# A change to a kernel

A Trainium2 kernel in raw Bass. Each change is traced through the code before it is run; then its result is given, and at the end why.

## The inputs

From the reference program:

~~~python
kernel_name = 'mk_gnn_ffn_d1_gnn_r32_c3d6ba'
~~~

The reference program's inputs, by name, type and shape:

~~~text
x: float32 [3125, 256]
src: int32 [53125]
dst: int32 [53125]
edge_attr_64: float32 [53125, 64]
node_vec1: float32 [3125, 1]
L0_gnn_W_self: float32 [256, 256]
L0_gnn_W_func: float32 [256, 256]
L0_gnn_W_att: float32 [1, 576]
L0_ffn_router_w: float32 [8, 256]
L0_ffn_w1: float32 [8, 682, 256]
L0_ffn_w2: float32 [8, 256, 682]
L0_ffn_w3: float32 [8, 682, 256]
~~~

## The kernel

This version passes the check below. Parts that the changes do not touch are left out, as marked.

~~~python
from contextlib import ExitStack
import concourse.bass as bass
from concourse import mybir
P = 128
N, C, EDGES, EF = 3125, 256, 53125, 64
E, H = 8, 682
TILES = -(-N // P)
NP = TILES * P
G = 512
KG = G // P
LOADS = 8
GROUPS = -(-EDGES // (LOADS * G)) * LOADS
RING = 4
PAIRS = GROUPS * TILES
PAD_DST = TILES * P
AHEAD = 12
BATCH = 4
BC = BATCH * KG
# ... lines 19 to 24 stand in the diff
W_LOADS = GROUPS // W_GROUPS
PARTS = ((0, 16), (16, 40), (40, 72), (72, GROUPS))
PART_AT = (0, 0, 9, 20)
# ... lines 28 to 32 left out
ZR = C + 2
TR = C + E
# ... lines 35 to 41 left out
HALF_P = P // 2
HPAD = NH * P
W1_AT, W3_AT, W2_AT = 0, KC * H, 2 * KC * H
# ... lines 45 to 56 stand in the diff
PEEL = 3
SP_PEEL = 4
S2 = 2 * TILES
RE = TILES * E
LATE = max(S2 * SLOTS + H + 2 * HPAD + NH * P + 2 * C, KC * NP)
# ... lines 62 to 65 left out
assert SLOTS % RING == 0 and GROUPS % 2 == 0 and SETTLED % BATCH == 0
def build(nc, x, src, src_batch, dst, dst_by_edge, dst_ends, mark_rows, wt, w_func, w_func_t, w_self_t, att_nodes, att_edge,
          router, experts, out):
    fp32, i32, bf16, fp32r = mybir.dt.float32, mybir.dt.int32, mybir.dt.bfloat16, mybir.dt.float32r
    ALU, ACT, AX = mybir.AluOpType, mybir.ActivationFunctionType, mybir.AxisListType
    ztab = nc.dram_tensor("ztab", [NP, ZR], fp32, kind="Internal").ap()
    marks_tab = nc.dram_tensor("marks_tab", [2, QE + 2, P], fp32, kind="Internal").ap()
    ttab = nc.dram_tensor("ttab", [NP, TR], fp32, kind="Internal").ap()
    with ExitStack() as ctx:
        def sb(name, shape, dt=fp32):
            return ctx.enter_context(nc.sbuf_tensor(name, shape, dt))
        def sem(name):
            return ctx.enter_context(nc.semaphore(name))
        with nc.sbuf_tensor("early", [P, 5, WE], fp32) as early:
            pass
        split_w = sb("split_w", [P, 4 * WE], fp32r)
        operands = sb("operands", [P, WE], fp32r)
        W = sb("W", [P, RAW, WE])
        acc = sb("acc", [P, (TILES + 1) * ZR])
        late = sb("late", [P, LATE])
        ident = sb("ident", [P, P])
        iota_row = sb("iota_row", [P, P])
        before = sb("before", [P, P])
        ones = sb("ones", [P, 2 * P])
        zero_rows = sb("zero_rows", [P, C])
        wself_sb = sb("wself_sb", [P, KC, C])
        router_sb = sb("router_sb", [P, KC, E])
        wfunc_sb = sb("wfunc_sb", [P, KC, C])
        mirror = sb("mirror", [P, P])
        edge_sb = sb("edge_sb", [P, 2 * QE])
        att_n = sb("att_n", [P, KC, 2])
        node_id = sb("node_id", [P, TILES])
        valid = sb("valid", [P, TILES])
        thr = sb("thr", [P, TILES])
        scal = sb("scal", [P, TILES * 3])
        den_col = sb("den_col", [P, TILES])
        eps = sb("eps", [P, 1])
        inv_den = sb("inv_den", [P, TILES])
        has_edge = sb("has_edge", [P, TILES])
        no_edge = sb("no_edge", [P, TILES])
        logits = sb("logits", [P, TILES * E])
        first_of = sb("first_of", [1, 2, GROUPS], i32)
        flag = sb("flag", [1, 1], i32)
# ... lines 109 to 115 stand in the diff
            n = 1
            for d in shape:
                n *= d
            words = n if dt != bf16 else n // 2
            v = region[:, at:at + words]
            if dt != fp32:
                v = v.bitcast(dt)
            if len(shape) == 2:
                v = v.rearrange("p (a b) -> p a b", b=shape[1])
            return v, at + words
        edge_score = edge_sb[:, 0:QE]
        dst_rel = edge_sb[:, QE:2 * QE]
# ... lines 128 to 133 left out
        src_here, o = carve(ef, o, [AHEAD // BATCH, BC], i32)
# ... lines 135 to 141 left out
        prob, o = carve(ef, o, [AHEAD * KG])
# ... lines 143 to 145 left out
        q_step, o = carve(ef, o, [RING, KG])
        bias, o = carve(ef, o, [2, 3])
        corr, o = carve(ef, o, [RING])
        small, o = carve(ef, o, [RING, 4])
        src_in, o = carve(ef, o, [LOADS, KG], i32)
        assert o <= 5 * WE
        x_all, o = carve(ef, 0, [TILES, C])
        dst_int, o = carve(ef, o, [3, QE], i32)
        broken, o = carve(ef, o, [QE])
        first_at, o = carve(ef, o, [GROUPS], i32)
        row_int, o = carve(ef, o, [4, G], i32)
# ... lines 157 to 160 left out
        first_i, o = carve(ef, o, [GROUPS], i32)
# ... lines 162 to 166 left out
        io_i, o = carve(ef, o, [P], i32)
        io_t, o = carve(ef, o, [TILES], i32)
        io_n, o = carve(ef, o, [TILES], i32)
# ... lines 170 to 184 left out
        s2_row, o = carve(W[:, 2, :], 0, [NP])
        marks_ab, o = carve(W[:, 2, :], o, [2, 4 * P])
        assert o <= WE
        wf_nat, o = carve(W[:, 2, :], 0, [KC, C])
        Wf = W[:, :, :].rearrange("p e w -> p (e w)")
        vec_in, o = carve(Wf, 0, [W_RING, W_GROUPS // 2 * G])
# ... lines 191 to 197 stand in the diff
        run_marks = [marks_ab[:, 0, :], marks_ab[:, 1, :], marks_c]
        xg_words = xg[:, :, :].rearrange("p a b -> p (a b)")
        att_pad, o = carve(xg_words, 0, [2 * GROUPS])
        score_rows, o = carve(xg_words, o, [G])
        assert o <= RING * TR
        hnT, o = carve(late, 0, [KC, NP])
        assert o <= LATE
        mask, o = carve(Wf, 0, [2, G])
        score, o = carve(Wf, o, [2, G])
        e_hi, o = carve(Wf, o, [2, G])
        e_lo, o = carve(Wf, o, [2, G])
        prob_n, o = carve(Wf, o, [2, G])
        probT, o = carve(Wf, o, [2, G])
        dst_in, o = carve(Wf, o, [LOADS * G], i32)
        assert o <= RAW * WE
        ohr, o = carve(acc, 0, [S2, P], bf16)
        oht, o = carve(acc, o, [S2, SLOTS], bf16)
        iota_b, o = carve(acc, o, [P], bf16)
        slots_f, o = carve(acc, o, [S2])
        slots_i, o = carve(acc, o, [S2], i32)
        st_i, o = carve(acc, o, [S2], i32)
        sr_i, o = carve(acc, o, [S2], i32)
# ... lines 220 to 224 left out
        io_slot, o = carve(acc, o, [SLOTS], i32)
        slot_no, o = carve(acc, o, [SLOTS])
        slot_b, o = carve(acc, o, [SLOTS], bf16)
        tok, o = carve(acc, o, [SLOTS])
        unused, o = carve(acc, o, [SLOTS])
        row_f, o = carve(acc, o, [SLOTS])
        exp_cmp, o = carve(acc, o, [SLOTS, E - 1])
        exp_f, o = carve(acc, o, [SLOTS])
        split_f, o = carve(acc, o, [SLOTS])
        behind_f, o = carve(acc, o, [SLOTS])
        p_plus1, o = carve(acc, o, [1])
        dump_p, o = carve(acc, o, [1])
        io_p, o = carve(acc, o, [1], i32)
        exp_neg, o = carve(acc, o, [E])
        io_e, o = carve(acc, o, [E], i32)
        assert o <= TILES * ZR
        moving, behind = carve(late, 0, [S2, 2 * SLOTS], bf16)
# ... lines 242 to 344 left out
        slots_ready = sem("slots_ready")
        experts_in = [sem(f"experts_in{k}") for k in range(RAW)]
        raw_in = sem("raw_in")
# ... lines 348 to 354 stand in the diff
        xT_lo_ready = sem("xT_lo_ready")
        up_a_psum = sem("up_a_psum")
        up_b_psum = sem("up_b_psum")
# ... lines 358 to 366 left out
        y_ready = sem("y_ready")
        y_added = sem("y_added")
        passed = {str(eng.engine): sem(f"passed{n}") for n, eng in enumerate((nc.vector, nc.gpsimd))}
        with ExitStack() as way:
            def way_sem(name):
                return way.enter_context(nc.semaphore(name))
# ... lines 373 to 384 left out
            top_ready = way_sem("top_ready")
            below_ready = way_sem("below_ready")
            prob_ready = way_sem("prob_ready")
# ... lines 388 to 393 stand in the diff
            run_marks_in = [way_sem(f"run_marks_in{k}") for k in range(AHEAD // BATCH)]
        with ExitStack() as way:
            def way_sem(name):
                return way.enter_context(nc.semaphore(name))
# ... lines 398 to 418 left out
        def run(eng, total, ring, peel, stages):
            def turn(r, k):
                for lag, stage in stages:
                    q, kk = divmod(k - lag, ring)
                    t = r * ring + (k - lag)
                    if isinstance(t, int) and not 0 <= t < total:
                        continue
                    stage(t, kk, r + q)
            rounds, rest = divmod(total, ring)
            for r in range(peel):
                for k in range(ring):
                    turn(r, k)
            if peel < rounds:
                with eng.Fori(peel, rounds) as r:
                    for k in range(ring):
                        turn(r, k)
            for k in range(rest + max(lag for lag, _ in stages)):
                turn(rounds + k // ring, k % ring)
        def at_least(t, n):
            return not isinstance(t, int) or t >= n
        def held(eng):
            eng.sem_inc(passed[str(eng.engine)], 1)
        def cols(t, n, width=None):
            return bass.ds(t * n, n if width is None else width)
# ... lines 443 to 446 left out
        def node(s):
            return node_id[:, bass.ds(s // GROUPS, 1)]
        def terms(s):
            return scal[:, bass.ds(s // GROUPS * 3, 3)]
        def old_max(s):
            return scal[:, bass.ds(s // GROUPS * 3 + 2, 1)]
        def raw(e, piece):
            a, b = PIECES[piece]
            return Wf[:, bass.ds((e % RAW) * WE + a, b - a)]
        def split(e, part, piece):
            a, b = PIECES[piece]
            return split_w[:, bass.ds((e % 2) * (2 * WE) + (part * WE + a), b - a)]
        def split_hi(eng, e):
            for piece in range(2):
                nc.scalar.activation(split(e, 0, piece), raw(e, piece), ACT.Copy).then_inc(hi_split, 1)
        def split_lo(eng, v, e, piece):
            eng.wait_ge(hi_split, 2 * e + (1 + piece))
            if not isinstance(e, int):
                eng.wait_ge(lo_split[piece], e)
                held(eng)
            v.tensor_tensor(split(e, 1, piece), raw(e, piece), split(e, 0, piece).bitcast(fp32), ALU.subtract)\
                .then_inc(lo_split[piece], 1)
        def at_new_expert(eng, t, work):
            if isinstance(t, int) and t == 0:
                return
            e = eng.value_load(split_next[0:1, bass.ds(t, 1)], min_val=0, max_val=E - 1)
            with eng.If(e > 0):
                eng.wait_ge(y_psum, t)
                work(e)
        def once(eng, value):
            return value if isinstance(value, int) else eng.snap(value)
        def branch(eng, in_order, general):
            eng.wait_ge(way_ready, 1)
            bad_at = eng.value_load(flag[0:1, 0:1], min_val=0, max_val=1)
            with eng.If(bad_at == 0):
                in_order()
            with eng.Else():
                general()
        def batch(k, r):
            return r * (AHEAD // BATCH) + k // BATCH
# ... lines 487 to 497 left out
        def window(eng, t):
            return eng.value_load(first_of[0:1, 0, bass.ds(t, 1)], min_val=0, max_val=NP - WIN)
        def tile_at(eng, t):
            return eng.value_load(first_of[0:1, 1, bass.ds(t, 1)], min_val=0, max_val=(TILES - 1) * ZR)
        @block.sync
        def _(sp):
# ... lines 504 to 507 left out
            for n, (t, m) in enumerate(X_LOADS):
# ... lines 509 to 511 left out
                if n == 2:
                    sp.dma_start(dst_int, dst_by_edge).then_inc(dst_in_now, 16)
# ... lines 514 to 518 left out
            def src_of(k, b):
                sp.dma_start(src_here[:, k, :], src_batch[bass.ds(b, 1), :, :].rearrange("b p k -> p (b k)"))\
# ... lines 521 to 552 left out
            def expert_load(e):
                sp.dma_start(W[:, e, :], experts[e, :, :]).then_inc(experts_in[e % RAW], 16)
            def node_load(j, k, r):
# ... lines 556 to 559 left out
                sp.dma_start(x_in[:, k, :], x[cols(j, P), :]).then_inc(x_loaded[k], 16)
                sp.dma_start(hn_in[:, k, :], ztab[cols(j, P), 0:C]).then_inc(x_loaded[k], 16)
                sp.dma_start(hnT_in[:, k, :].rearrange("p (c n) -> p c n", n=P), hnT[:, :, cols(j, P)]).then_inc(x_loaded[k], 16)
            def in_order():
# ... lines 564 to 579 left out
                def marks_load(t, k, r):
                    if k % BATCH:
                        return
                    b = batch(k, r)
# ... lines 584 to 586 left out
                    for i, (of, lo) in enumerate(((0, 0), (0, 1), (1, 2), (1, 1))):
                        sp.dma_start(run_marks[slot][0:BC, i * P:(i + 1) * P],
                                     marks_tab[of, bass.ds(b * BC + lo, BC), :]).then_inc(run_marks_in[slot], 16)
                run(sp, GROUPS, AHEAD, SP_PEEL, [(0, src_load), (0, vectors_later), (0, marks_load),
                                                 (SETTLED + 13, tiled(node_load))])
                sp.wait_ge(stream_over, 1)
                for e in range(len(EXPERTS_AFTER), RAW):
                    expert_load(e)
            def general():
                later_vectors(W_LOADS)
                sp.wait_ge(edge_score_ready, len(PARTS))
                def load(n, k, r):
# ... lines 599 to 601 left out
                    sp.dma_start(src_in[:, k, :], src[bass.ds(g, 1), :, :].rearrange("g p k -> p (g k)"))\
# ... lines 603 to 605 left out
                    sp.dma_start(dst_in[:, k * G:(k + 1) * G], dst[bass.ds(g, 1), :].to_broadcast([P, G]))\
# ... lines 607 to 610 left out
                run(sp, PAIRS, LOADS, 2, [(0, load), (2, loaded)])
                sp.wait_ge(stream_over, 1)
                run(sp, TILES, NODE_RING, TILES // NODE_RING, [(0, node_load)])
                for e in range(RAW):
                    expert_load(e)
            branch(sp, in_order, general)
            for e in range(RAW):
                sp.wait_ge(experts_in[e], 16)
# ... lines 619 to 623 left out
            sp.wait_ge(gates_ready, 1)
            sp.dma_start(ttab[:, C:TR].rearrange("(t p) e -> p t e", p=P), gates).then_inc(gates_stored, 16)
            sp.wait_ge(gates_stored, 16)
# ... lines 627 to 634 stand in the diff
        @block.gpsimd
        def _(pool):
            nc.gpsimd.memset(att_pad, 0.0).then_inc(att_padded, 1)
# ... lines 638 to 654 left out
            def in_order():
                def gather(t, k, r):
# ... lines 657 to 660 left out
                    if at_least(t, AHEAD):
                        pool.wait_ge(sums_psum, t - AHEAD + 1)
                    held(pool)
                    for c in range(KG):
                        nc.gpsimd.indirect_dma_start(
                            out=zg[:, k * KG + c, :], out_offset=None, in_=ztab,
                            in_offset=bass.IndirectOffsetOnAxis(
                                ap=src_here[:, k // BATCH, k % BATCH * KG + c:k % BATCH * KG + c + 1], axis=0))\
                            .then_inc(z_gathered[k], 16)
                run(pool, GROUPS, AHEAD, GROUPS // AHEAD, [(0, gather)])
            def general():
                pool.wait_ge(edge_score_ready, len(PARTS))
                def gather(n, k, r):
# ... lines 674 to 676 left out
                    held(pool)
                    for c in range(KG):
                        nc.gpsimd.indirect_dma_start(
                            out=zg[:, k * KG + c, :], out_offset=None, in_=ztab,
                            in_offset=bass.IndirectOffsetOnAxis(ap=src_in[:, k, c:c + 1], axis=0))\
                            .then_inc(load_gathered[k], 16)
                def add_s1(n, k, r):
                    pool.wait_ge(load_gathered[k], 16 * KG * (r + 1))
                    nc.gpsimd.tensor_tensor(q[:, k * KG:(k + 1) * KG], edge_score[:, cols(group(n), KG)],
                                            zg[:, k * KG:(k + 1) * KG, C], ALU.add).then_inc(q_of_load, 1)
                run(pool, PAIRS, LOADS, 2, [(0, gather), (1, add_s1)])
            branch(pool, in_order, general)
            pool.wait_ge(x2_ready, TILES)
            nc.gpsimd.iota(io_slot, pattern=[[1, SLOTS]], base=0, channel_multiplier=0).then_inc(late_ramps, 1)
# ... lines 691 to 698 stand in the diff
                pool.wait_ge(both_stored[k], 32 * uses(k))
            pool.wait_ge(slots_ready, 1)
            def add(t, k, r):
# ... lines 702 to 726 stand in the diff
            def root(t):
                act.wait_ge(stats_ready, t + 1)
                nc.scalar.activation(std[:, t:t + 1], mv2a[:, t, 1:2], ACT.Sqrt, bias=eps[:, 0:1]).then_inc(std_ready, 1)
# ... lines 730 to 766 left out
            def share_of(j, k, r):
# ... lines 768 to 770 left out
                nc.scalar.activation(share, acc[:, cols(j, ZR, C)], ACT.Copy,
                                     scale=inv_den[:, cols(j, 1)]).then_inc(share_ready, 1)
# ... lines 773 to 777 left out
            def idle_of(j, k, r):
# ... lines 779 to 782 left out
                nc.scalar.activation(idle[:, k, :], hn_in[:, k, :], ACT.Copy,
                                     scale=no_edge[:, cols(j, 1)]).then_inc(idle_ready, 1)
            def std2(j, k, r):
                act.wait_ge(stats2_ready, j + 1)
                nc.scalar.activation(norm2[:, k, 0:1], mv2[:, k, 1:2], ACT.Sqrt, bias=eps[:, 0:1])\
                    .then_inc(std2_ready, 1)
            def hn_second(j, k, r):
# ... lines 790 to 793 left out
                nc.scalar.activation(hn[:, k, :], x2[:, k, :], ACT.Identity, bias=norm2[:, k, 2:3],
                                     scale=norm2[:, k, 1:2]).then_inc(hn2_ready, 1)
# ... lines 796 to 800 left out
            def x2_store(j, k, r):
                act.wait_ge(x2_ready, j + 1)
                act.dma_start(out[cols(j, P), :], x2[:, k, :]).then_inc(both_stored[k], 16)
            def hn2_store(j, k, r):
                act.wait_ge(hn2_ready, j + 1)
                act.dma_start(ttab[cols(j, P), 0:C], hn[:, k, :]).then_inc(both_stored[k], 16)
            def in_order():
                def later_scores(t, k, r):
# ... lines 809 to 811 left out
                def back_copy(t, k, r):
                    if k % BATCH:
                        return
                    act.wait_ge(runs_back, batch(k, r) + 1)
                    if at_least(t, BATCH):
                        act.wait_ge(top_ready, batch(k, r))
                    nc.scalar.activation(back_sb, ps[4][:, 0:2 * BC], ACT.Copy).then_inc(back_ready, 1)
                def exps(t, k, r):
                    if k % BATCH:
                        return
                    act.wait_ge(below_ready, batch(k, r) + 1)
                    nc.scalar.activation(prob[:, k * KG:k * KG + BC], below, ACT.Exp).then_inc(prob_ready, 1)
                    act.wait_ge(prob_ready, batch(k, r) + 1)
# ... lines 825 to 840 stand in the diff
                    last.then_inc(hot_prob, 1)
                run(act, GROUPS, AHEAD, PEEL, [(7, exps), (7, spread), (6, back_copy), (6, distance), (0, later_scores),
                                               (SETTLED + 12, tiled(aggT_copy)), (SETTLED + 10, tiled(share_of)),
# ... lines 844 to 846 left out
            def general():
                for part in range(1, len(PARTS)):
                    scores_copy(part)
                def q_copy(s, k, r):
                    if at_least(s, RING):
                        act.wait_ge(scores_psum, s - RING + 1)
                    act.wait_ge(q_of_load, s + 1)
                    nc.scalar.activation(q_step[:, k, :], q[:, cols(s % LOADS, KG)], ACT.Copy).then_inc(q_ready, 1)
                def exps(s, k, r):
# ... lines 856 to 859 left out
                    nc.scalar.activation(e_hi[:, b, :], score[:, b, :], ACT.Exp, bias=bias[:, b, 0:1],
                                         scale=1.0).then_inc(exps_done, 1)
                    nc.scalar.activation(e_lo[:, b, :], score[:, b, :], ACT.Exp, bias=bias[:, b, 1:2],
                                         scale=SLOPE).then_inc(exps_done, 1)
                    if at_least(s, RING):
                        act.wait_ge(acc_done, s - RING + 1)
                    nc.scalar.activation(corr[:, k:k + 1], bias[:, b, 2:3], ACT.Exp).then_inc(exps_done, 1)
# ... lines 867 to 872 left out
                run(act, PAIRS, RING, 2, [(0, q_copy), (2, exps), (3, probT_copy)])
                run(act, TILES, NODE_RING, TILES // NODE_RING, [(0, share_of), (1, aggT_copy), (0, idle_of), (3, std2), (3, x2_store),
# ... lines 875 to 883 left out
            def hi_parts(t, k, r):
# ... lines 885 to 888 left out
            def xT_copy(t, k, r):
# ... lines 890 to 894 left out
            def silu_first(t, k, r):
# ... lines 896 to 899 left out
            def hidT_copy(t, k, r):
# ... lines 901 to 904 left out
                nc.scalar.activation(hidT_hi[:, 4 * P:6 * P], ps[7][:, 0:2 * P], ACT.Copy).then_inc(hidT_hi_ready, 1)
            def silu_second(t, k, r):
                if at_least(t, 1):
# ... lines 908 to 914 stand in the diff
            pe.wait_ge(pool_consts, 4)
            pe.wait_ge(att_in, 16 * 2)
# ... lines 917 to 930 left out
            def s_of(t):
# ... lines 932 to 935 left out
                at = 2 * (t - n * KG)
                for c in range(KC):
                    last = mm(ps[5 + n % 2][:, at:at + 2], hnT[:, c, t * P:(t + 1) * P], att_v[:, c, :],
# ... lines 939 to 1014 left out
            def in_order():
                def later_scores(t, k, r):
# ... lines 1017 to 1021 left out
                def score_rows_of(t, k, r):
                    if k % BATCH:
                        return
                    at = k * KG
                    pe.wait_ge(e_ready, t + BATCH + 1 if not isinstance(t, int) else min(t + BATCH + 1, GROUPS))
                    if at_least(t, BATCH):
                        pe.wait_ge(runs_ready, batch(k, r))
                    for i, (lo, order) in enumerate(((0, ident), (1, ident), (2, mirror), (1, mirror))):
                        last = mm(ps[0][0:BC, i * P:(i + 1) * P], e_ring[:, at + lo:at + lo + BC], order[:, :],
                                  start=True, stop=True)
                    last.then_inc(rows_psum, 1)
                def runs_T(t, k, r):
                    if k % BATCH:
                        return
                    pe.wait_ge(runs_ready, batch(k, r) + 1)
                    if at_least(t, BATCH):
                        pe.wait_ge(back_ready, batch(k, r))
                    if at_least(t, BEHIND * BATCH):
                        pe.wait_ge(aggT_ready, batch(k, r) - BEHIND + 1)
# ... lines 1041 to 1044 left out
                def mirror_back(t, k, r):
                    if k % BATCH:
                        return
                    pe.wait_ge(back_ready, batch(k, r) + 1)
                    mm(ps[5][:, 0:BC], mirror[:, :], back_sb[:, BC:2 * BC], start=True, stop=True).then_inc(mirrored, 1)
                def share_behind(j, k, r):
                    rows_back = j + BEHIND
                    pe.wait_ge(back_ready, min(rows_back, GROUPS // BATCH) if isinstance(j, int) else rows_back)
                    share_T(j, k, r)
# ... lines 1054 to 1059 stand in the diff
                    for c in range(KG):
                        last = mm(ps[2 + k // 2 % 2][:, 0:ZR], prob_hot[:, k % 3, c * P:(c + 1) * P], zg[:, k * KG + c, :],
                                  start=(k % 2 == 0 and c == 0), stop=(k % 2 == 1 and c == KG - 1))
                    last.then_inc(sums_psum, 1)
                run(pe, GROUPS, AHEAD, PEEL, [(4, score_rows_of), (8, weighted), (6, mirror_back),
                                              (SETTLED + 11, tiled(share_behind)), (SETTLED + 13, tiled(node_parts)),
                                              (SETTLED + 19, tiled(hn2_T)), (SETTLED + 21, tiled(logits_of)),
                                              (5, runs_T), (0, later_scores)])
            def general():
# ... lines 1069 to 1087 left out
                def weighted(s, k, r):
                    b = k % 2
                    at = once(pe, (s % LOADS) * (KG * ZR))
# ... lines 1091 to 1093 left out
                    for c in range(KG):
                        last = mm(ps[4 + b][:, 0:ZR], probT[:, b, c * P:(c + 1) * P], zg_flat[:, bass.ds(at + c * ZR, ZR)],
                                  start=(c == 0), stop=(c == KG - 1))
                    last.then_inc(sum_psum, 1)
                run(pe, PAIRS, RING, 2, [(0, scores), (3, weighted), (2, prob_T)])
                run(pe, TILES, NODE_RING, TILES // NODE_RING, [(0, share_T), (1, node_parts), (5, hn2_T), (5, logits_of)])
# ... lines 1100 to 1106 left out
            for q in range(S2):
                last = mm(ps[2][:, 0:2 * SLOTS], ohr[:, q, :], moving[:, q, :], start=(q == 0),
# ... lines 1109 to 1113 left out
            def tokens_T(t, k, r):
                pe.wait_ge(row_gathered[k], 16 * (r + 1))
                if at_least(t, 1):
                    pe.wait_ge(xT_lo_ready, t)
                transposed(ps[4], xg[:, k, 0:C]).then_inc(xT_psum, 1)
            def up(e, k, lo, n, banks):
                at = once(pe, (e % 2) * (2 * WE) + lo)
# ... lines 1121 to 1129 left out
            def up_first(t, k, r):
# ... lines 1131 to 1133 left out
                for piece in range(2):
                    pe.wait_ge(lo_split[piece], e + 1)
# ... lines 1136 to 1151 left out
            def down(t, k, r):
                two = once(pe, (expert(t) % 2) * 2)
                pe.wait_ge(hidT_hi_ready, 2 * (t + 1))
                if at_least(t, 1):
                    pe.wait_ge(y_ready, t)
# ... lines 1157 to 1169 left out
        def _(dve):
# ... lines 1171 to 1187 left out
            def hn_of(t):
                dve.wait_ge(rstd_ready, t + 1)
                v.tensor_scalar(rows[:, t, 0:C], x_all[:, t, :], mv2a[:, t, 0:1], rstd[:, t:t + 1], ALU.subtract,
                                ALU.mult).then_inc(hn_ready, 1)
# ... lines 1192 to 1206 left out
            here, behind_it, far = (dst_int[:, i, :] for i in range(3))
# ... lines 1208 to 1215 left out
            link(v.tensor_tensor(broken, here, far, ALU.is_equal))
# ... lines 1217 to 1229 left out
            v.tensor_copy(iota_row[:, :], io_i)
# ... lines 1231 to 1234 left out
            v.tensor_scalar(valid[:, :], node_id[:, :], float(N), None, ALU.is_lt)
            v.tensor_scalar(first_at, first_i, P - 1, None, ALU.bitwise_and)
            link(v.tensor_scalar(dst_int[:, 2, :], here, P - 1, None, ALU.bitwise_and))
# ... lines 1238 to 1244 stand in the diff
            for i in range(2):
                link(v.tensor_tensor(row_marks[0:GROUPS, i, :], row_int[0:GROUPS, 2 * i, :], row_int[0:GROUPS, 2 * i + 1, :],
                                     ALU.not_equal))
                v.tensor_scalar(row_marks[0:GROUPS, i, :], row_marks[0:GROUPS, i, :], MASKED, None, ALU.mult)\
# ... lines 1249 to 1258 left out
            def den_of(j, k, r):
                den = acc[:, bass.ds(j * ZR + (C + 1), 1)]
                v.tensor_scalar(has_edge[:, cols(j, 1)], den, 0.0, None, ALU.is_gt)
                v.tensor_scalar(no_edge[:, cols(j, 1)], den, 0.0, None, ALU.is_le)
                v.tensor_scalar(den_col[:, cols(j, 1)], den, 1e-30, None, ALU.max).then_inc(den_clear, 1)
                dve.wait_ge(den_clear, j + 1)
                v.reciprocal(inv_den[:, cols(j, 1)], den_col[:, cols(j, 1)]).then_inc(den_ready, 1)
            def x_plus_hn(j, k, r):
                dve.wait_ge(x_loaded[k], 48 * (r + 1))
                v.tensor_tensor(x_hn[:, k, :], x_in[:, k, :], hn_in[:, k, :], ALU.add).then_inc(xhn_ready, 1)
            def where_edge(j, k, r):
                dve.wait_ge(hs_psum, j + 1)
                dve.wait_ge(idle_ready, j + 1)
                v.scalar_tensor_tensor(idle[:, k, :], ps[6][:, 0:C], has_edge[:, cols(j, 1)], idle[:, k, :],
                                       ALU.mult, ALU.add).then_inc(or_idle, 1)
            def residual(j, k, r):
# ... lines 1275 to 1279 left out
                v.scalar_tensor_tensor(x2[:, k, :], idle[:, k, :], 0.0, x_hn[:, k, :], ALU.max, ALU.add)\
# ... lines 1281 to 1284 left out
            def mean_var2(j, k, r):
                dve.wait_ge(bn2_done, j + 1)
                held(dve)
# ... lines 1288 to 1291 left out
            def neg_mean2(j, k, r):
                dve.wait_ge(rstd2_ready, j + 1)
                v.scalar_tensor_tensor(norm2[:, k, 2:3], mv2[:, k, 0:1], -1.0, norm2[:, k, 1:2], ALU.mult,
                                       ALU.mult).then_inc(norm2_ready, 1)
            def logit_copy(j, k, r):
                dve.wait_ge(logit_psum, j + 1)
                v.tensor_copy(logits[:, cols(j, E)], ps[7][:, C:C + E]).then_inc(logit_ready, 1)
            def in_order():
                near = iota_row[:, 0:WIN].unsqueeze(1).to_broadcast([P, KG, WIN])
                at_window = []
                def later_scores(t, k, r):
# ... lines 1303 to 1305 left out
                def runs(t, k, r):
                    if k % BATCH:
                        return
                    b = batch(k, r)
# ... lines 1310 to 1313 left out
                    held(dve)
                    v.tensor_tensor_scan(run_max[0:BC, :], run_marks[k // BATCH][0:BC, :], ps[0][0:BC, 0:G], MASKED,
                                         ALU.add, ALU.max).then_inc(runs_ready, 1)
                def plus_s1(t, k, r):
                    at_window.append(window(dve, t))
                    dve.wait_ge(z_gathered[k], 16 * KG * (r + 1))
                    v.tensor_tensor(score0[:, k % 2, :], edge_score[:, cols(t, KG)],
                                    zg[:, k * KG:(k + 1) * KG, C], ALU.add).then_inc(with_s1, 1)
                    v.tensor_tensor(hot, near, dst_rel[:, cols(t, KG)].unsqueeze(2).to_broadcast([P, KG, WIN]),
                                    ALU.is_equal).then_inc(hot_ready, 1)
                def s2_at(t, k, r):
                    dve.wait_ge(hot_ready, t + 1)
                    v.tensor_tensor(hot_s2, hot, s2_row[:, bass.ds(at_window.pop(), WIN)].unsqueeze(1)
                                    .to_broadcast([P, KG, WIN]), ALU.mult).then_inc(hot_s2_ready, 1)
                def s2_sum(t, k, r):
                    dve.wait_ge(hot_s2_ready, t + 1)
                    v.tensor_reduce(from_dst[:, k % 2, :], hot_s2, AX.X, ALU.add).then_inc(from_dst_ready, 1)
                def plus_s2(t, k, r):
                    dve.wait_ge(with_s1, t + 1)
                    dve.wait_ge(from_dst_ready, t + 1)
                    v.tensor_tensor(score1[:, k % 2, :], score0[:, k % 2, :], from_dst[:, k % 2, :], ALU.add)\
                        .then_inc(with_both, 1)
                def leaky(t, k, r):
# ... lines 1337 to 1342 left out
                    for to, of, n in places:
                        s = score1[:, k % 2, of:of + n]
                        last = v.scalar_tensor_tensor(e_ring[:, to:to + n], s, SLOPE, s, ALU.mult, ALU.max)
                    last.then_inc(e_ready, 1)
                def largest(t, k, r):
                    if k % BATCH:
                        return
                    b = batch(k, r)
# ... lines 1351 to 1356 stand in the diff
                    dve.wait_ge(top_ready, batch(k, r) + 1)
                    v.tensor_tensor(below, e_ring[:, 1 + k * KG:1 + k * KG + BC], seg_max, ALU.subtract)\
                        .then_inc(below_ready, 1)
                def add_sums(t, k, r):
# ... lines 1361 to 1363 left out
                    at = tile_at(dve, t - 1)
                    dve.wait_ge(sums_psum, t + 1)
# ... lines 1366 to 1370 left out
                    for to, of, done in ((at, here_first, sums_added), (at + ZR, here_next, next_added)):
                        v.scalar_tensor_tensor(acc[:, bass.ds(to, ZR)], ps[2 + k // 2 % 2][:, 0:ZR], of[:, cols(t - 1, 1)],
                                               acc[:, bass.ds(to, ZR)], ALU.mult, ALU.add).then_inc(done, 1)
# ... lines 1374 to 1380 left out
                run(dve, GROUPS, AHEAD, PEEL, [(5, runs), (7, largest), (0, plus_s1), (7, shifted_down), (9, add_sums),
                                               (0, s2_at), (SETTLED + 9, tiled(settled_den)),
                                               (SETTLED + 14, tiled(where_edge)), (0, s2_sum),
                                               (SETTLED + 13, tiled(x_plus_hn)), (SETTLED + 14, tiled(residual)),
# ... lines 1385 to 1391 stand in the diff
                    scores_kept(part)
                dve.wait_ge(ones_set, 2)
                v.memset(scal_by_tile[:, :, 2], NO_MAX).then_inc(scal_set, 1)
                v.tensor_scalar(scal_by_tile[:, :, 1], scal_by_tile[:, :, 0], SLOPE, None, ALU.mult).then_inc(scal_set, 1)
                dve.wait_ge(scal_set, 2)
                def mask_of(s, k, r):
                    dve.wait_ge(dst_here_now, s + 1)
                    v.tensor_scalar(mask[:, k % 2, :], dst_in[:, cols(s % LOADS, G)], node(s),
                                    MASKED, ALU.not_equal, ALU.mult).then_inc(masked, 1)
                def largest(s, k, r):
# ... lines 1402 to 1404 left out
                    held(dve)
                    v.tensor_tensor_reduce(out=score[:, b, :], in0=ps[b][:, 0:G], in1=mask[:, b, :], scale=1.0,
                                           scalar=2 * MASKED, op0=ALU.add, op1=ALU.max,
                                           accum_out=small[:, k, 0:1]).then_inc(max_done, 1)
                def with_s2(s, k, r):
                    dve.wait_ge(max_done, s + 1)
                    v.tensor_scalar(small[:, k, 1:2], small[:, k, 0:1], terms(s)[:, 0:1], None, ALU.add)\
                        .then_inc(plus_s2, 1)
                def leaky(s, k, r):
                    dve.wait_ge(plus_s2, s + 1)
                    v.scalar_tensor_tensor(small[:, k, 2:3], small[:, k, 1:2], SLOPE, small[:, k, 1:2], ALU.mult,
                                           ALU.max).then_inc(leaky_done, 1)
                def new_max(s, k, r):
# ... lines 1418 to 1423 left out
                    v.tensor_scalar(bias[:, k % 2, :], terms(s), small[:, k, 3:4], None,
                                    ALU.subtract).then_inc(bias_ready, 1)
                def keep_max(s, k, r):
                    dve.wait_ge(bias_ready, s + 1)
                    held(dve)
# ... lines 1429 to 1434 left out
                def add_sum(s, k, r):
# ... lines 1436 to 1438 left out
                    at = acc[:, cols(tile(s), ZR)]
                    v.scalar_tensor_tensor(at, at, corr[:, k:k + 1], ps[4 + k % 2][:, 0:ZR], ALU.mult, ALU.add)\
# ... lines 1441 to 1498 left out
            link(v.tensor_tensor(slot, slot, e8[:, 4, :].unsqueeze(2).to_broadcast([P, E, TILES]), ALU.add))
            for c, top in enumerate((top0, top1)):
                link(v.tensor_tensor(cand, top, slot.rearrange("p e t -> p t e"), ALU.mult))
                link(v.tensor_reduce(slots_f[:, c * TILES:(c + 1) * TILES], cand, AX.X, ALU.add))
# ... lines 1503 to 1507 left out
            link(v.tensor_scalar(sr_f, sr_f, 1.0, None, ALU.add))
            for c in range(2):
                a = sr_f[:, c * TILES:(c + 1) * TILES]
                link(v.tensor_tensor(a, a, valid[:, :], ALU.mult))
                v.tensor_copy(tile_b[:, c * TILES:(c + 1) * TILES], iota_row[:, 0:TILES])
            link(v.tensor_scalar(sr_f, sr_f, -1.0, None, ALU.add))
            v.tensor_copy(sr_b, sr_f)
            v.tensor_copy(st_b, st_f)
            v.tensor_copy(iota_b, iota_row[:, :])
# ... lines 1517 to 1519 left out
            link(v.tensor_scalar(dump_p, p_plus1, float(DUMP), None, ALU.add))
            v.tensor_tensor(ohr, iota_b.unsqueeze(1).to_broadcast([P, S2, P]),
                            sr_b.unsqueeze(2).to_broadcast([P, S2, P]), ALU.is_equal)
            link(v.tensor_tensor(oht, slot_b.unsqueeze(1).to_broadcast([P, S2, SLOTS]),
                                 st_b.unsqueeze(2).to_broadcast([P, S2, SLOTS]), ALU.is_equal))
            v.tensor_tensor(moving[:, :, 0:SLOTS], oht, tile_b.unsqueeze(2).to_broadcast([P, S2, SLOTS]),
                            ALU.mult)
            link(v.tensor_scalar(moving[:, :, SLOTS:2 * SLOTS], oht, p_plus1, None, ALU.mult))
            v.memset(tick[:, :], 0.0).then_inc(onehot_ready, 1)
            link(v.tensor_tensor(exp_cmp, e8[:, 3, 1:E].unsqueeze(1).to_broadcast([P, SLOTS, E - 1]),
                                 slot_no.unsqueeze(2).to_broadcast([P, SLOTS, E - 1]), ALU.is_le))
            link(v.tensor_reduce(exp_f, exp_cmp, AX.X, ALU.add))
            link(v.tensor_copy(expert_of[0:1, :], exp_f[0:1, :]))
            link(v.memset(split_f, 0.0))
            link(v.tensor_scalar(behind_f, exp_f, 1.0, None, ALU.add))
            link(v.scalar_tensor_tensor(behind_f, exp_f, float(E - 1), behind_f, ALU.is_lt, ALU.mult))
            link(v.tensor_tensor(split_f[:, 1:SLOTS], exp_f[:, 1:SLOTS], exp_f[:, 0:SLOTS - 1], ALU.subtract))
            link(v.tensor_tensor(split_f, split_f, behind_f, ALU.mult))
            link(v.tensor_copy(split_next[0:1, :], split_f[0:1, :]))
            dve.wait_ge(token_psum, 1)
            link(v.tensor_copy(tok, ps[2][:, SLOTS:2 * SLOTS]))
            link(v.scalar_tensor_tensor(tok, ps[2][:, 0:SLOTS], float(P), tok, ALU.mult, ALU.add))
            link(v.tensor_scalar(tok, tok, -1.0, None, ALU.add))
            link(v.tensor_scalar(unused, tok, 0.0, None, ALU.is_lt))
            link(v.scalar_tensor_tensor(row_f, unused, dump_p, tok, ALU.mult, ALU.add))
            link(v.tensor_scalar(tok, tok, 0.0, None, ALU.max))
            pair = slot_rows[:, :].rearrange("p (t c) -> p t c", c=2)
            v.tensor_copy(pair[:, :, 0], tok)
            link(v.tensor_copy(pair[:, :, 1], row_f))
# ... lines 1549 to 1554 stand in the diff
                    .then_inc(hid_a_ready, 1)
            def hid_second(t, k, r):
                dve.wait_ge(silu_b, t + 1)
                v.tensor_tensor(hid[:, k % 2, H + HALF_P - REST:H + HALF_P], s_act[:, H - REST:H], ps[3][:, HB - REST:HB],
                                ALU.mult).then_inc(hid_b_ready, 1)
                v.tensor_tensor(hid[:, k % 2, HA:H], s_act[:, HA:H], ps[3][:, 0:HB], ALU.mult)\
                    .then_inc(hid_b_ready, 1)
            def xT_low(t, k, r):
                dve.wait_ge(xT_ready, t + 1)
                at = slice((k % 2) * C, (k % 2 + 1) * C)
                v.tensor_tensor(xT_lo[:, at], ps[4][:, 0:C], xT_hi[:, at].bitcast(fp32), ALU.subtract)\
                    .then_inc(xT_lo_ready, 1)
            def hidT_low(t, k, r):
                if at_least(t, 1):
                    dve.wait_ge(y_psum, t)
                for bank, lo, hi, copied in ((ps[6], 0, 4, 1), (ps[7], 4, 5, 2)):
                    dve.wait_ge(hidT_hi_ready, 2 * t + copied)
                    at = slice(lo * P, hi * P)
                    v.tensor_tensor(hidT_lo[:, at], bank[:, lo % 4 * P:lo % 4 * P + (hi - lo) * P],
                                    hidT_hi[:, at].bitcast(fp32), ALU.subtract)
# ... lines 1575 to 1577 left out
            def lo_piece(t, k, r):
                at_new_expert(dve, t, lambda e: split_lo(dve, v, e, 0))
            def gated(t, k, r):
                e = dve.value_load(expert_of[0:1, bass.ds(t, 1)], min_val=0, max_val=E - 1)
# ... lines 1582 to 1584 left out
                e = once(dve, e + (k * TR + C))
                v.tensor_scalar(y_part[:, :], ps[5][:, C:2 * C], xg_flat[:, bass.ds(e, 1)], None, ALU.mult)\
                    .then_inc(y_half, 1)
# ... lines 1588 to 1594 stand in the diff
    import numpy as np
    import concourse.bacc as bacc
    from concourse.bass_utils import run_bass_kernel_spmd
# ... lines 1598 to 1607 left out
    w2p = np.concatenate([w2t, blank, w2t[:, H - REST:], blank], axis=1)
# ... lines 1609 to 1614 left out
    turned = [a.reshape(QE, P)[:, ::-1].reshape(-1) for a in (near, following)]
    mark_rows = np.stack([a.reshape(GROUPS, G) for a in (near, prev, turned[0], turned[1])], axis=1)
    by_edge = np.stack([a.reshape(QE, P).T for a in shifts], axis=1)
    ends = np.stack([near.reshape(GROUPS, G)[:, 0], near.reshape(GROUPS, G)[:, -1]])[None]
    arrays = {
# ... lines 1620 to 1634 left out
        "in_experts": f(np.concatenate([up[0], up[1], down], axis=2)),
# ... lines 1636 to 1643 left out
~~~

## The check

Each version is built for the chip and then run in the instruction-level simulator with its race detector on. The run must end, and the outputs must be finite and agree with the reference within bounds. A version can fail by a data race, a semaphore race, a deadlock, NaN or inf, wrong values, a read of memory that it has not written, or a refusal by the build. The simulator fills memory that was never written with NaN and refuses most reads of bytes that still belong to an earlier tile. The race detector takes semaphore waits and drains, with what follows from them, as order. Queue order serves between TensorE's matmuls and transposes, except in the row-tile case below; on another engine it does not order a compute instruction's write after an earlier compute instruction's read, whatever the distance. It also counts as data races, when nothing orders them, two engines on one PSUM bank and 32-partition quadrant, reads included; two matmuls from different row tiles of one tiling mode into one bank and quadrant; and two Pool instructions in which different Q7 cores both read or both write the same 16 partitions, the cores being counted from each operand's start partition. A wait on an engine's compute instruction covers its earlier compute instructions. Most reads of SBUF or PSUM bytes last written under another tensor's name are refused, padding included.

## Change 1, to the kernel above

~~~diff
--- before.py
+++ after.py
@@ -19,6 +19,7 @@
 WIN = 40
 PAIR = 2 * G
 SETTLED = 12
+BY_ACT = 2
 BEHIND = SETTLED // BATCH + 2
 W_RING = 5
 W_GROUPS = 4
@@ -45,12 +46,12 @@
 WE = W2_AT + NH * C
 RAW = 3
 PIECES = ((0, 2 * WE // 3), (2 * WE // 3, WE))
+CHUNKS = [(i * WE // 8, (i + 1) * WE // 8) for i in range(8)]
 SLOTS = (2 * N + E * (P - 1)) // P
 DUMP = NP
 OUT_ROWS = NP + P
 NODE_RING = AHEAD // BATCH
 SUM_LAG = 4
-IX_RING = 2 * RING
 SLOPE = 0.01
 QE = GROUPS * G // P
 EXPERTS_AFTER = (44,)
@@ -109,7 +110,6 @@
         split_next = sb("split_next", [1, SLOTS], i32)
         expert_of = sb("expert_of", [1, SLOTS], i32)
         slot_rows = sb("slot_rows", [P, SLOTS * 2], i32)
-        row_ix = sb("row_ix", [P, IX_RING, 2], i32)
         xg = sb("xg", [P, RING, TR])
         tick = sb("tick", [P, 1])
         def carve(region, at, shape, dt=fp32):
@@ -191,7 +191,7 @@
         prob_hot, o = carve(Wf, max(o, WE), [3, KG * P])
         here_first, o = carve(Wf, o, [GROUPS])
         here_next, o = carve(Wf, o, [GROUPS])
-        dst_neg, o = carve(Wf, o, [QE])
+        dst_at, o = carve(Wf, o, [QE])
         run_max, o = carve(Wf, o, [4 * P])
         marks_c, o = carve(Wf, o, [4 * P])
         assert o <= 2 * WE
@@ -348,7 +348,6 @@
         hi_split = sem("hi_split")
         lo_split = [sem(f"lo_split{p}") for p in range(2)]
         finish_over = sem("finish_over")
-        ix_ready = sem("ix_ready")
         row_gathered = [sem(f"row_gathered{k}") for k in range(RING)]
         xT_psum = sem("xT_psum")
         xT_ready = sem("xT_ready")
@@ -388,6 +387,7 @@
             neg_ready = way_sem("neg_ready")
             dist_ready = way_sem("dist_ready")
             hot_prob = way_sem("hot_prob")
+            hot_prob_too = way_sem("hot_prob_too")
             sums_psum = way_sem("sums_psum")
             sums_added = way_sem("sums_added")
             next_added = way_sem("next_added")
@@ -627,8 +627,9 @@
             for e in range(RAW, E):
                 for piece in range(2):
                     sp.wait_ge(lo_split[piece], e + 1 - RAW)
-                sp.dma_start(W[:, e % RAW, :], experts[e, :, :]).then_inc(experts_in[e % RAW], 16)
-                sp.wait_ge(experts_in[e % RAW], 16 * (e // RAW + 1))
+                for n, (a, b) in enumerate(CHUNKS):
+                    sp.dma_start(W[:, e % RAW, a:b], experts[e, :, a:b]).then_inc(experts_in[e % RAW], 16)
+                    sp.wait_ge(experts_in[e % RAW], 16 * (1 + len(CHUNKS) * (e // RAW - 1) + n + 1))
                 sp.sem_inc(raw_in, 1)
             sp.wait_ge(dump_stored, 16)
             sp.wait_ge(y_added, 16 * SLOTS)
@@ -691,8 +692,6 @@
             nc.gpsimd.iota(io_p, pattern=[[0, 1]], base=1, channel_multiplier=1).then_inc(late_ramps, 1)
             nc.gpsimd.iota(io_e, pattern=[[1, E]], base=-E, channel_multiplier=0).then_inc(late_ramps, 1)
             pool.wait_ge(finish_over, 1)
-            for piece in range(2):
-                split_lo(pool, nc.gpsimd, 0, piece)
             pool.wait_ge(gates_stored, 16)
             pool.wait_ge(dump_stored, 16)
             for k in range(NODE_RING):
@@ -702,25 +701,23 @@
                 pool.wait_ge(y_ready, t + 1)
                 if at_least(t, 1):
                     pool.wait_ge(y_added, 16 * t)
-                held(pool)
                 nc.gpsimd.indirect_dma_start(
-                    out=out, out_offset=bass.IndirectOffsetOnAxis(ap=row_ix[:, k, 1:2], axis=0),
+                    out=out, out_offset=bass.IndirectOffsetOnAxis(ap=slot_rows[:, 2 * t + 1:2 * t + 2], axis=0),
                     in_=y_out[:, k % 2, :], in_offset=None, compute_op=ALU.add).then_inc(y_added, 16)
             def gather_rows(t, k, r):
-                nc.gpsimd.tensor_copy(row_ix[:, k, :], slot_rows[:, cols(t, 2)]).then_inc(ix_ready, 1)
-                pool.wait_ge(ix_ready, t + 1)
-                held(pool)
+                if at_least(t, RING):
+                    pool.wait_ge(y_ready, t - RING + 1)
                 nc.gpsimd.indirect_dma_start(
-                    out=xg[:, k % RING, :], out_offset=None, in_=ttab,
-                    in_offset=bass.IndirectOffsetOnAxis(ap=row_ix[:, k, 0:1], axis=0))\
-                    .then_inc(row_gathered[k % RING], 16)
+                    out=xg[:, k, :], out_offset=None, in_=ttab,
+                    in_offset=bass.IndirectOffsetOnAxis(ap=slot_rows[:, 2 * t:2 * t + 1], axis=0))\
+                    .then_inc(row_gathered[k], 16)
             def lo_piece(t, k, r):
                 at_new_expert(pool, t, lambda e: split_lo(pool, nc.gpsimd, e, 1))
             def second_expert(t, k, r):
                 if isinstance(t, int) and t == RING - 1:
                     for piece in range(2):
                         split_lo(pool, nc.gpsimd, 1, piece)
-            run(pool, SLOTS, IX_RING, 1, [(4, add), (0, gather_rows), (0, second_expert), (3, lo_piece)])
+            run(pool, SLOTS, RING, SLOTS // RING, [(0, gather_rows), (4, add), (0, second_expert), (5, lo_piece)])
         @block.scalar
         def _(act):
             act.wait_ge(eps_ready, 1)
@@ -825,16 +822,16 @@
                     nc.scalar.activation(prob_neg[:, k * KG:k * KG + BC], prob[:, k * KG:k * KG + BC], ACT.Copy,
                                          scale=-1.0).then_inc(neg_ready, 1)
                 def distance(t, k, r):
-                    for c in range(KG):
+                    for c in range(BY_ACT):
                         last = nc.scalar.activation(dist[:, k % 2, c * P:(c + 1) * P], iota_row[:, :], ACT.Abs,
-                                                    bias=dst_neg[:, cols(t * KG + c, 1)], scale=1.0)
+                                                    bias=dst_at[:, cols(t * KG + c, 1)], scale=-1.0)
                     last.then_inc(dist_ready, 1)
                 def spread(t, k, r):
                     act.wait_ge(neg_ready, batch(k, r) + 1)
                     act.wait_ge(dist_ready, t + 1)
                     if at_least(t, 3):
                         act.wait_ge(sums_psum, t - 2)
-                    for c in range(KG):
+                    for c in range(BY_ACT):
                         at = k * KG + c
                         last = nc.scalar.activation(prob_hot[:, k % 3, c * P:(c + 1) * P], dist[:, k % 2, c * P:(c + 1) * P],
                                                     ACT.Relu, bias=prob[:, at:at + 1], scale=prob_neg[:, at:at + 1])
@@ -908,7 +905,7 @@
                     act.wait_ge(hid_b_ready, 2 * t)
                 act.wait_ge(up_b_psum, t + 1)
                 nc.scalar.activation(s_act[:, HA:H], ps[2][:, 0:HB], ACT.Silu).then_inc(silu_b, 1)
-            run(act, SLOTS, RING, 1, [(2, hi_parts), (1, silu_first), (2, hidT_copy), (0, xT_copy), (1, silu_second)])
+            run(act, SLOTS, RING, 1, [(3, hi_parts), (1, silu_first), (2, hidT_copy), (0, xT_copy), (1, silu_second)])
         @block.tensor
         def _(pe):
             mm, tr = nc.tensor.matmul, nc.tensor.transpose
@@ -1054,6 +1051,7 @@
                 def weighted(t, k, r):
                     u = pair_no(k, r)
                     pe.wait_ge(hot_prob, t + 1)
+                    pe.wait_ge(hot_prob_too, t + 1)
                     if k % 2 == 0 and at_least(u, 2):
                         pe.wait_ge(sums_added, u - 1)
                         pe.wait_ge(next_added, u - 1)
@@ -1238,7 +1236,7 @@
             v.tensor_copy(first_f, first_at)
             link(v.tensor_scalar(first_of[0:1, 1, :], first_of[0:1, 0, :], 7, None, ALU.logical_shift_right))
             v.tensor_scalar(first_of[0:1, 1, :], first_of[0:1, 1, :], float(ZR), None, ALU.mult)
-            v.tensor_scalar(dst_neg, dst_int[:, 2, :], -1.0, None, ALU.mult)
+            v.tensor_copy(dst_at, dst_int[:, 2, :])
             v.tensor_scalar(here_first, first_f, node_id[:, 0:1], None, ALU.is_le)
             link(v.tensor_scalar(here_next, first_f, node_id[:, 0:1], None, ALU.is_gt))
             dve.wait_ge(row_int_in, 16)
@@ -1351,6 +1349,15 @@
                     dve.wait_ge(back_ready, b + 1)
                     dve.wait_ge(mirrored, b + 1)
                     v.tensor_tensor(seg_max, back_sb[:, 0:BC], ps[5][:, 0:BC], ALU.max).then_inc(top_ready, 1)
+                def spread_rest(t, k, r):
+                    dve.wait_ge(prob_ready, batch(k, r) + 1)
+                    if at_least(t, 3):
+                        dve.wait_ge(sums_psum, t - 2)
+                    for c in range(BY_ACT, KG):
+                        at = k * KG + c
+                        last = v.tensor_scalar(prob_hot[:, k % 3, c * P:(c + 1) * P], iota_row[:, :],
+                                               dst_at[:, cols(t * KG + c, 1)], prob[:, at:at + 1], ALU.is_equal, ALU.mult)
+                    last.then_inc(hot_prob_too, 1)
                 def shifted_down(t, k, r):
                     if k % BATCH:
                         return
@@ -1385,7 +1392,7 @@
                                                (0, plus_s2), (SETTLED + 15, tiled(stats2)), (SETTLED + 17, tiled(inv_std2)),
                                                (0, leaky), (SETTLED + 15, tiled(mean_var2)),
                                                (SETTLED + 17, tiled(neg_mean2)), (SETTLED + 22, tiled(logit_copy)),
-                                               (0, later_scores)])
+                                               (7, spread_rest), (0, later_scores)])
                 v.memset(tick[:, :], 0.0).then_inc(stream_over, 1)
             def general():
                 for part in range(1, len(PARTS)):
@@ -1549,6 +1556,8 @@
             link(v.memset(hid[:, :, H:HPAD], 0.0))
             dve.wait_ge(gates_stored, 16)
             v.memset(tick[:, :], 0.0).then_inc(slots_ready, 1)
+            for piece in range(2):
+                split_lo(dve, v, 0, piece)
             def hid_first(t, k, r):
                 dve.wait_ge(silu_a, t + 1)
                 v.tensor_tensor(hid[:, k % 2, 0:HA], s_act[:, 0:HA], ps[1][:, 0:HA], ALU.mult)\
@@ -1588,7 +1597,7 @@
                 dve.wait_ge(y_half, t + 1)
                 v.scalar_tensor_tensor(y_out[:, k % 2, :], ps[5][:, 0:C], xg_flat[:, bass.ds(e, 1)], y_part[:, :],
                                        ALU.mult, ALU.add).then_inc(y_ready, 1)
-            run(dve, SLOTS, RING, 1, [(2, lo_piece), (1, hid_first), (2, hidT_low), (0, xT_low), (1, hid_second),
+            run(dve, SLOTS, RING, 1, [(1, hid_first), (2, hidT_low), (0, xT_low), (1, hid_second), (3, lo_piece),
                                       (2, gated)])
 def kernel(x, src, dst, edge_attr_64, node_vec1, L0_gnn_W_self, L0_gnn_W_func, L0_gnn_W_att,
            L0_ffn_router_w, L0_ffn_w1, L0_ffn_w2, L0_ffn_w3):
~~~

### Trace

1. Hunks in order.
 - `BY_ACT = 2` is added. `CHUNKS` cuts WE into 8. `IX_RING`, `row_ix` and `ix_ready` go.
 - `dst_neg` becomes `dst_at`, same size and place. Semaphore `hot_prob_too` is new.
 - SP loads experts 3 to 7 in eight chunks, each waited on.
 - Pool loses `split_lo` of expert 0. `add` and `gather_rows` index by `slot_rows` directly. The Pool run is fully unrolled with new lags.
 - Act does half of `distance` and `spread`. `hi_parts` moves to lag 3.
 - PE `weighted` waits on `hot_prob_too`.
 - DVE gains `spread_rest` at lag 7 and `split_lo(dve, v, 0, piece)` after `slots_ready`. Its `lo_piece` moves to lag 3.

2. Chunked loads. With KC = 2, H = 682 and NH = 6, WE = 2728 + 1536 = 4264, so a chunk is 533 words. For e = 3 the waits are `16 * (1 + 0 + n + 1)`, from 32 to 144. The first load left 16 and each chunk adds 16, so the values match. For e = 6 the base is 1 + 8, and 160 follows 144. Every chunk is awaited before the next, so no count is ambiguous. Overwriting waits on `lo_split[piece]` at e + 1 - RAW, and each lo split waited on `hi_split`, so both readers are covered, provided those counts name the right increments.

3. `dst_at` and `distance`. `tensor_copy` of int32 into fp32 gives +dst. Act now computes Abs(-iota + dst), which equals the earlier distance. Relu(prob - prob·distance) is prob at distance 0 and 0 elsewhere. `spread_rest` computes (iota == dst)·prob, the same value, with two fp32 pointer scalars. The values agree.

4. Does `spread_rest` race on `prob_hot`? Act writes columns c = 0, 1 and DVE writes c = 2, 3 of slot k % 3. Both wait `sums_psum` at t - 2, meaning that step t - 3 was read by PE. AHEAD = 12 is a multiple of 3, so slots follow t. PE waits for both semaphores at t + 1. The disjoint halves and `dve.wait_ge(sums_psum, t - 2)` close it.

5. Does Act overwrite `prob` while DVE reads it? `exps` of batch b + 3 waits `below_ready` at b + 4. That increment is on a DVE compute instruction issued after `spread_rest` of batch b, and a wait on an engine's compute instruction covers its earlier compute instructions. Closed.

6. Can `spread_rest` deadlock? At turn k = 8, DVE has issued `shifted_down`'s `below` for its batch before it waits for `prob_ready`. Act's `exps` is first in its turn and needs that `below`. `sums_psum` at t - 2 concerns a step already issued two turns earlier. No cycle shows in printed lines; some tiled stages are left out.

7. `gather_rows`. For t = 4 it waits `y_ready` at 1, so tile 0's gate read of `xg` slot 0 is done, and its transpose came before. For t = 55 it waits 52. `slot_rows` has no later writer, and `slots_ready` follows its writes. SLOTS = 7266 // 128 = 56, so 14 rounds of 4 are all unrolled and t stays an int. In `add`, kk % 2 equals t % 2, so `y_out` is the right half. Removing `ix_ready` removes only the wait on the copy that is gone.

8. Do the new lags stall? Pool runs `lo_piece(t)` after `gather_rows(t + 5)`, which waits `y_ready` at t + 2. This blocks if tile t + 1 or t + 2 already needs the next expert's split. DVE's `lo_piece(t)` follows `hid_first(t + 2)`, so an expert needs at least three tiles. About 6250 / 8 = 781 assignments give six or seven tiles each, so this closes for ordinary routing.

9. `split_lo` of expert 0 on DVE: data. It waits `hi_split` at 1 + piece, reads `raw(0)` and the hi half, and writes `split(0, 1, piece)`. Pool's expert 1 writes the other half, e % 2 = 1. The bytes are disjoint, so there is no data race here.

10. `split_lo` of expert 0 on DVE: semaphores. Each call increments `lo_split[piece]`. Before the change Pool did expert 0 then expert 1 in one queue, so count 1 meant expert 0. Now DVE does expert 0 and Pool still does expert 1 in `second_expert` at t = RING - 1 = 3. What orders the two increments?
 - Pool passes `pool.wait_ge(slots_ready, 1)`. That increment is on the `tick` memset, issued before DVE's two splits, so it does not cover them.
 - Pool turns 0 to 3 issue gathers 0 to 3. `at_least(t, RING)` is false for each, so no `y_ready` wait occurs. `add` at lag 4 starts only at turn 4.
 - Inside `split_lo(pool, nc.gpsimd, 1, piece)` the wait is `hi_split` at 3 + piece, an Act count. The ordering wait `eng.wait_ge(lo_split[piece], e)` stands under `if not isinstance(e, int)`, and e is the int 1, so it is skipped.
 Act's issue of expert 1's hi split is in left-out lines; no printed line ties it to DVE's lo split.

11. Consequence. `up_first` on PE does `pe.wait_ge(lo_split[piece], e + 1)`; for expert 0 that is 1. If Pool's increment for expert 1 lands first, a count of 1 does not show that DVE's `split(0, 1, piece)` is written. Even when DVE usually lands first, two unordered engines can each supply count 1. SP's `wait_ge(lo_split[piece], 1)` before loading expert 3 over W slot 0 has this ambiguity, while DVE may still read `raw(0)`.

12. Later splits: for e ≥ 2 from a register, the wait on `lo_split[piece]` at e makes the order between DVE and Pool explicit. Only the integer case is open.

13. Weighing. The stream changes, gathers and chunk counts close. The fault met first is `lo_split`: a wait for 1 that either DVE's expert 0 or Pool's expert 1 can satisfy. The same gap might be reported as a data race on `split_w`, but the ambiguous wait comes first. The forecast is a semaphore race, with the reservation that Act's hidden lines might delay expert 1's hi split.

Verdict before the run: it fails with a semaphore race (chance of passing: 14 in 100).

### Result

The version failed with a semaphore race.

~~~text
SemaphoreRace: SP (I-983) waits for semaphore $192 lo_split0 >= 1, which can be met by DVE (I-17908) (incremented it to 1) and also by Pool (I-3196) (incremented it to 2): on hardware the wait may pass after either.
~~~

## Trying a fix

Step 10 found this: `$192 lo_split0` is `lo_split[0]`, and SP's wait for 1 precedes expert 3's load. DVE (I-17908) splits expert 0; Pool (I-3196) splits expert 1, skipping the integer-guarded wait. That guard must admit e = 1, which mends both pieces.

~~~diff
--- before.py
+++ after.py
@@ -462,5 +462,5 @@
         def split_lo(eng, v, e, piece):
             eng.wait_ge(hi_split, 2 * e + (1 + piece))
-            if not isinstance(e, int):
+            if at_least(e, 1):
                 eng.wait_ge(lo_split[piece], e)
                 held(eng)
~~~

Pool's expert 1 now waits for DVE's expert 0 on each piece, so increment 2 follows increment 1 and every wait for 1 is settled. DVE needs only `hi_split` there, so Pool's new wait likely closes no cycle. Register values behave as before, and no space is added. The remaining risk is a fault the first one hid: DVE's early write to `split_w`, or the new lags. A pass is the likelier outcome. Chance of passing: 83 in 100.

The patched version passed the check.

The pass confirms that ordering Pool's expert 1 split behind DVE's expert 0 split, piece by piece, is enough for the check; the patched version was not run on a chip. It cures the fault. It gives up the overlap of those two splits on one piece, and Pool's later gathers queue behind the wait. The guard also adds two `held` increments on Pool, one for each piece. That the new wait closes no cycle rested on left-out lines, in which Act issues the hi splits; the run ended without a deadlock. The forecast's feared second fault did not appear. No further printed place shows the slip.

## Why change 1 failed

A wait for a count can stand for one expert only if each uncounted increment is ordered after the wait, or after the increments that the wait counted. The message applies that rule. Before the change one Pool queue issued both experts' splits in turn. A chip could be harmed (not run): SP may load expert 3 over `W` slot 0 while DVE still reads `raw(0)`.

The trace in hindsight. Steps 10 and 11 decided it: the first found the skipped ordering wait, the second the SP wait that the run reported. Recounted and holding: 533 words per chunk, waits 32 to 144, then 160; 56 slots in 14 rounds; `gather_rows` waits 1 at t = 4 and 52 at t = 55.

The result settles step 10's doubt whether Act's hidden lines order expert 1 after DVE's split: they do not. Step 6 rested partly on left-out tiled stages and step 8 on a guess of balanced routing; the patched version, which keeps those lines, ended without a deadlock. Step 13's alternative, a data race on `split_w`, was not what the run reported.

To carry over. When one of several counted increments moves to another engine, check that every later increment of that semaphore is ordered after it, or after the waits that count it, above all where a helper skips the ordering wait for Python-int arguments.
